# A change to a kernel

A Trainium2 kernel in raw Bass. Each change is traced through the code before it is run; then its result is given, and at the end why.

## The inputs

From the reference program:

~~~python
kernel_name = 'mk_decoder_preln_d1_seqx_r4_e38f59'
~~~

The reference program's inputs, by name, type and shape:

~~~text
x: float32 [2, 1024, 256]
ctx_1024: float32 [2, 154, 256]
mask_BxS2_ik0: int32 [2, 154]
L0_attn_norm_w: float32 [256]
L0_attn_in_w: float32 [1288, 256]
L0_attn_conv_w: float32 [768, 4]
L0_attn_conv_b: float32 [768]
L0_attn_dt_bias: float32 [8]
L0_attn_A_log: float32 [8]
L0_attn_D_param: float32 [8]
L0_attn_gnorm_w: float32 [512]
L0_attn_out_w: float32 [256, 512]
L0_attn_scorer_w1: float32 [64, 256]
L0_attn_scorer_w2: float32 [1, 64]
L0_attn_summ_w: float32 [64, 256]
L0_attn_q_w: float32 [64, 256]
L0_attn_k_w: float32 [64, 64]
L0_attn_v_w: float32 [256, 64]
L0_attn_gate_w: float32 [256, 512]
L0_xattn_q_w: float32 [256, 256]
L0_xattn_q_b: float32 [256]
L0_xattn_k_w: float32 [256, 256]
L0_xattn_k_b: float32 [256]
L0_xattn_v_w: float32 [256, 256]
L0_xattn_v_b: float32 [256]
L0_ffn_Wr: float32 [8, 256]
L0_ffn_br: float32 [8]
L0_ffn_W1: float32 [8, 1024, 256]
L0_ffn_b1: float32 [8, 1024]
L0_ffn_W2: float32 [8, 256, 1024]
L0_ffn_b2: float32 [8, 256]
~~~

## The kernel

This version passes the check below. Parts that the changes do not touch are left out, as marked.

~~~python
from contextlib import ExitStack
import numpy as np
import concourse.bass as bass
from concourse import mybir
F32 = mybir.dt.float32
I32 = mybir.dt.int32
BF16 = mybir.dt.bfloat16
ALU = mybir.AluOpType
ACT = mybir.ActivationFunctionType
AX = mybir.AxisListType.X
ds = bass.ds
P = 128
EPS = 1e-5
NEG = -1e30
B, T, D = 2, 1024, 256
NT = B * T // P
TB = T // P
KD = D // P
DI, NS, H, HP = 512, 128, 8, 64
TAPS = 4
NZ, NX = DI // P, (DI + 2 * NS) // P
# ... lines 22 to 24 left out
LK, XH, HD = 154, 16, 16
KT = 32
KM = LK - KT
GH, NG = 4, 4
NE, FF = 8, 1024
NFF = FF // P
NB = NT + NE - 1
# ... lines 32 to 54 left out
def at(name):
    return events_of(name).index(name) + 1
def build(nc, a, out):
    x_flat = a["x"].rearrange("b t d -> (b t) d")
    out_flat = out.rearrange("b t d -> (b t) d")
    with ExitStack() as ctx:
        def sb(name, shape, dt=F32):
            return ctx.enter_context(nc.sbuf_tensor(name, shape, dt))
# ... lines 63 to 67 left out
        dve_once, act_once, pool_once, pe_once = sem("dve_once"), sem("act_once"), sem("pool_once"), sem("pe_once")
# ... lines 69 to 74 left out
        pair = [ctx.enter_context(nc.psum_tensor(f"pair{i}", [P, 2, 512], F32)) for i in range(2)]
        bank = [pair[i // 2][:, i % 2, :] for i in range(4)]
# ... lines 77 to 80 left out
        ybuf = sb("ybuf", [P, NT * D])
# ... lines 82 to 118 left out
        assert place[0] <= 2 * NE * KD * FF
        ident = sb("ident", [P, P])
# ... lines 121 to 123 left out
        w_out = sb("w_out", [P, NZ, D])
# ... lines 125 to 145 left out
        w1 = arena[:, 0:NE * KD * FF].rearrange("p (e k f) -> p e k f", e=NE, k=KD)
        UP = NE * KD * FF
# ... lines 148 to 151 left out
        ctxT = cut([B, KD, LK])
        after_loads = place[0]
        X_WORDS = 2 * KD * NG * P + B * KD * P + B * NG * GH * LK + 2 * B * XH * (HD + 1)
# ... lines 155 to 174 left out
        assert place[0] <= 2 * NE * KD * FF
# ... lines 176 to 182 left out
        gate_w = sb("gate_w", [P, 2 * KD, D])
        prob_b = sb("prob_b", [P, XH * LK])
        q_mem = prob_b[0:SD, 0:B * T]
# ... lines 186 to 198 left out
        keys = cut([B, NG, GH * LK])
# ... lines 200 to 202 left out
        qT = cut([2, NG, P])
        assert place[0] + XH * LK <= 2 * NE * KD * FF
        prob_a = cut([XH * LK])
        prob = (prob_a, prob_b[:, :])
        prob_m = [v[:, 0:XH * KM].rearrange("p (h n) -> p h n", h=XH) for v in prob]
        prob_t = [v[:, XH * KM:].rearrange("p (h n) -> p h n", h=XH) for v in prob]
        probT = ybuf[:, 0:(XH + NG) * P].rearrange("p (h n) -> p h n", h=XH + NG)
        st4 = ybuf[:, (XH + NG) * P:(XH + NG) * P + 4 * D].rearrange("p (a d) -> p a d", a=4)
        head_o = ybuf[:, (XH + NG) * P + 2 * D:(XH + NG) * P + 4 * D].rearrange("p (a d) -> p a d", a=2)
        bias_rows = sb("bias_rows", [NG, 2, GH, 32])
        bias_cols = sb("bias_cols", [P, 2, NG])
        rows1 = w_out[0:1, :, :].rearrange("p k n -> p (k n)")
        mask_i = rows1[:, 0:B * LK].bitcast(I32)
        mask_row = rows1[:, B * LK:2 * B * LK]
        vb_row = rows1[:, 2 * B * LK:2 * B * LK + D]
        mask_sel = rows1[:, 2 * B * LK + D:2 * B * LK + D + P]
# ... lines 219 to 221 left out
        w2 = arena[:, NE * KD * FF:].rearrange("p (e f d) -> p e f d", e=NE, f=NFF)
        x2_rows = nc.dram_tensor("x2_rows", [B * T, D], F32, kind="Internal").ap()
        NOWHERE = 2 * B * T
        def parts(v, *shapes):
            at_, out_ = 0, []
            for shape in shapes:
                n = int(np.prod(shape))
                w = v[:, at_:at_ + n]
                if len(shape) == 2:
                    w = w.rearrange("p (a b) -> p a b", a=shape[0])
                if len(shape) == 3:
                    w = w.rearrange("p (a b c) -> p a b c", a=shape[0], b=shape[1])
                out_.append(w)
                at_ += n
            return out_
        g_flat = gate_w[:, :, :].rearrange("p k n -> p (k n)")
        b1_cols, w_route, br_row = parts(g_flat, [NE * NFF], [KD, NE], [NE])
        ints = g_flat[:, 512:].bitcast(I32)
        token_i, expert_i, desc_i, thr_i, blk_i, slot_i = parts(ints, [NT], [NB], [NE], [NB + 1], [NB], [P])
        logits, hot, slot_t, before, blocks_c, expert_c, desc, blk_n, first_blk, best, slot_f, expert_f = parts(
            w_out[:, :, :].rearrange("p k n -> p (k n)"), [NT, NE], [NT, NE], [NT, NE], [NT + 1, NE], [NE, NT], [NB, NE],
            [NE], [NB], [NE + 1], [NT], [NT], [NB])
        onepos, held, past = parts(ybuf[:, :], [NT, P], [NT, 3, NB], [NT, NB + 1])
        thr, token_f, slot_n, in_blk, found = parts(dts[:, :, :].rearrange("p a n -> p (a n)"), [NB + 1], [NT], [P], [NT], [3, NB])
        nowhere, = parts(dts[:, 4, :], [NB])
# ... lines 247 to 253 stand in the diff
        N_SMALL = 8
        @block.sync
        def _(sp):
            for q in range(4):
                sp.dma_start(xres[:, 4 * q:4 * q + 4, :],
                             x_flat[q * BLK:(q + 1) * BLK, :].rearrange("(t p) d -> p t d", p=P)
                             ).then_inc(S(f"x_loaded{q}"), 16)
            sp.dma_start(w_in, a["attn_in_wT"].rearrange("(k p) n -> p k n", p=P)).then_inc(S("w_loaded"), 16)
            sp.dma_start(w_out[:, :, :], a["attn_out_wT"].rearrange("(k p) n -> p k n", p=P)
# ... lines 263 to 265 left out
            def load_chunk(t, p, wait):
                first, used = (sp.snap(t * P), sp.snap(t - 1)) if wait else (t * P, 0)
                if wait:
                    sp.wait_ge(S("inter_mm"), used)
                sp.dma_start(xbc[:, p, :, :], xbcT[:, :, ds(first, P)]).then_inc(S(f"chunk_loaded{p}"), 16)
            load_chunk(0, 0, False)
            load_chunk(1, 1, False)
            with sp.Fori(1, NT // 2) as i:
# ... lines 274 to 297 left out
            for e in range(NE):
                sp.dma_start(w1[:, e, :, :], a["W1T"][e].rearrange("(k p) f -> p k f", p=P)).then_inc(S("w1_loaded"), 16)
            sp.wait_ge(S("gate_tanh"), 2 * NBLK)
            for dst, src in ((b1_cols, a["b1"]), (w_route, a["WrT"].rearrange("(k p) n -> p k n", p=P)),
# ... lines 302 to 307 left out
            for e in range(NE):
                sp.dma_start(w2[:, e, :, :], a["W2T"][e].rearrange("(f p) d -> p f d", p=P)).then_inc(S("w2_loaded"), 16)
            for e in range(NE):
                sp.dma_start(b2_rows[:, e, :], a["b2"][e].partition_broadcast(P)).then_inc(S("w2_loaded"), 16)
        @block.gpsimd
        def _(pool):
            pool.memset(ones[:, :], 1.0).then_inc(pool_once, reached("ones_set"))
            pool.memset(ident[:, :], 0.0).then_inc(pool_once, reached("mask_init"))
            pool.wait_ge(pool_once, at("ones_set"))
            pool.wait_ge(pool_once, at("mask_init"))
            pool.affine_select(out=ident[:, :], in_=ident[:, :], compare_op=ALU.not_equal, fill=1.0, base=0,
# ... lines 319 to 328 left out
            with pool.Fori(0, NBLK) as blk:
                for f in range(NXP):
# ... lines 331 to 333 left out
                    pool.tensor_tensor(xbcT[:, f, ds(blk * BLK, BLK)], tanh_c[:, f, :], conv[:, f, :], ALU.add
# ... lines 335 to 340 left out
            def make_seg(t, p, wait):
                if wait:
                    pool.wait_ge(S("seg_mm"), t - 1)
                pool.tensor_tensor(seg[:, p, :, :], tri_le[:, :].unsqueeze(1).broadcast_to([P, H, P]),
                                   heads(dta[:, ds(t * H, H)], P), ALU.mult).then_inc(S("seg_ready"), 1)
# ... lines 346 to 351 left out
            def decay_state(t):
# ... lines 353 to 355 left out
                pool.tensor_tensor(sv, sv, heads(dec[:, ds(t * H, H)], HP), ALU.mult).then_inc(S("state_decayed"), 1)
# ... lines 357 to 365 left out
            def step(t, p, first=False):
                make_seg(t + 2, p, True)
                make_m(t + 1, 1 - p)
                decay_state(t)
                if not first:
                    sum_squares(t - 1, 1 - p)
            step(0, 0, True)
            step(1, 1)
            with pool.Fori(1, NT // 2 - 1) as i:
                step(2 * i, 0)
                step(2 * i + 1, 1)
# ... lines 377 to 382 left out
            pool.iota(tile_i[:, :], pattern=[[0, B], [P, TB]], base=0, channel_multiplier=0)
            pool.iota(pos_i[:, :], pattern=[[1, POOL]], base=0, channel_multiplier=0).then_inc(pool_once, reached("pos_set"))
            with pool.Fori(0, NT // 2) as i:
# ... lines 386 to 405 left out
            for b in range(B):
                pool.tensor_copy(tail_ctx[:, b, :, :].rearrange("p k (r c) -> p k r c", c=KT),
                                 ctxT[:, b, :, KM:LK].unsqueeze(2).broadcast_to([P, KD, GH, KT])).then_inc(S("pads_ready"), 1)
            pool.memset(v_tail, 0.0).then_inc(S("pads_zero"), 1)
            pool.memset(v_main, 1.0).then_inc(S("pads_zero"), 1)
            pool.memset(keys, 0.0).then_inc(S("pads_zero"), 1)
# ... lines 412 to 418 left out
            pool.iota(blk_i, pattern=[[1, NB]], base=0, channel_multiplier=0).then_inc(pool_once, reached("counters_set"))
# ... lines 420 to 437 left out
            def store(n, p):
                pool.wait_ge(S("yo_ready"), n + 1)
# ... lines 440 to 449 left out
            pool.wait_ge(S("out_stored0"), 16 * (NB // 2 + 1))
            pool.wait_ge(S("out_stored1"), 16 * (NB // 2))
        @block.scalar
        def _(act):
# ... lines 454 to 463 left out
            act.activation(nrm[:, 0, :], mv[:, :, 1], ACT.Sqrt, bias=eps_col[:, :]).then_inc(act_once, reached("ln_sd"))
            act.wait_ge(dve_once, at("rms_var"))
            act.activation(nrm[:, 2, :], nrm[:, 1, :], ACT.Sqrt, bias=eps_col[:, :]).then_inc(act_once, reached("rms_sd"))
            for n in range(NT // 2):
                act.wait_ge(S("xn_turned"), n + 1)
                act.activation(featT[:, :, 2 * n * P:(2 * n + 2) * P].rearrange("p k (t n) -> p t k n", t=2),
                               bank[n % 4][:, :].rearrange("p (t k n) -> p t k n", t=2, k=KD), ACT.Copy).then_inc(S("xnT_ready"), 1)
# ... lines 471 to 474 left out
            act.activation(dt_exp, dt_exp, ACT.Ln, bias=1.0).then_inc(act_once, reached("dt_ln"))
# ... lines 476 to 480 left out
            with act.Fori(0, B) as b:
                with act.Fori(0, NBLK // B) as j:
# ... lines 483 to 487 left out
                    for f in range(NX):
# ... lines 489 to 492 left out
                        act.activation(raw[:, f, TAPS - 1:], bank[(NZ + f) % 5][:, :], ACT.Copy).then_inc(S("raw_ready"), 1)
# ... lines 494 to 519 left out
            def keep_out(t, first=False):
                act.wait_ge(S("out_mm"), t + 1)
                i = act.activation(y_tok[:, ds(t, 1), :].rearrange("p a d -> p (a d)"), bank[7][:, 0:D], ACT.Copy)
                if not first:
                    i = act.activation(ssq[:, 0, ds(t - 1, 1)], bank[7][:, D:D + 1], ACT.Copy)
# ... lines 525 to 529 left out
            def act_step(t, p, first=False):
                square(t - 1, 1 - p)
                decay_matrix(t + 1, 1 - p, True)
                keep_out(t - 1, first)
            act_step(1, 1, True)
            act_step(2, 0)
            with act.Fori(1, NT // 2 - 1) as i:
# ... lines 537 to 543 left out
            act.activation(ssq[:, 0, NT - 1:NT], bank[7][:, D:D + 1], ACT.Copy).then_inc(S("out_kept"), 1)
            act.wait_ge(S("out_kept"), NT + 1)
            act.activation(ssq[:, 1, :], ssq[:, 0, :], ACT.Sqrt, bias=eps_col[:, :], scale=1.0 / DI).then_inc(act_once, reached("gn_sd"))
# ... lines 547 to 549 left out
            for n in range(NT // 2):
                act.wait_ge(S("y_turned"), n + 1)
                act.activation(featT[:, :, 2 * n * P:(2 * n + 2) * P].rearrange("p k (t n) -> p t k n", t=2),
                               bank[n % 4][:, :].rearrange("p (t k n) -> p t k n", t=2, k=KD), ACT.Copy).then_inc(S("yT_ready"), 1)
# ... lines 554 to 557 left out
            for n in range(NBLK):
                act.wait_ge(S("q_mem_mm"), n + 1)
                act.activation(q_mem[:, n * BLK:(n + 1) * BLK], bank[n][0:SD, :], ACT.Copy).then_inc(S("q_mem_ready"), 1)
            for b in range(B):
                act.wait_ge(S("pool_tok_turned"), b + 1)
                act.activation(pool_tokT[:, b, :, :], mem_bank[b][0][:, 0:KD * POOL].rearrange("p (k n) -> p k n", k=KD), ACT.Copy
                               ).then_inc(S("pool_tokT_ready"), 1)
            for b in range(B):
                act.wait_ge(S("pool_mm"), b + 1)
                act.activation(poolT[0:SD, b, :], mem_bank[b][1][0:SD, 0:POOL], ACT.Copy).then_inc(S("poolT_ready"), 1)
            for b in range(B):
                act.wait_ge(S("key_mm"), b + 1)
                act.activation(keyT[0:SD, b, :], mem_bank[b][0][0:SD, 0:POOL], ACT.Copy, scale=0.25).then_inc(S("keyT_ready"), 1)
            def stage_q(n, first=False):
                if not first:
                    act.wait_ge(S("logit_mm"), n)
                act.activation(q_now[0:SD, :], q_mem[:, ds(n * BLK, BLK)], ACT.Copy).then_inc(S("q_now_ready"), 1)
# ... lines 575 to 578 left out
            def keep_retrieved(n):
                act.wait_ge(S("attn_turned"), n + 1)
                act.activation(attnT[0:POOL, :], bank[2][0:POOL, :], ACT.Copy).then_inc(S("attnT_ready"), 1)
                for m in range(KD):
                    act.wait_ge(S("ret_mm"), KD * n + m + 1)
                    act.activation(retT[:, m, :], bank[3 + m][:, :], ACT.Copy).then_inc(S("retT_ready"), 1)
# ... lines 585 to 590 left out
            with act.Fori(0, NBLK - 1) as n:
# ... lines 592 to 598 left out
            act.activation(nrm[:, 0, :], mv[:, :, 1], ACT.Sqrt, bias=eps_col[:, :]).then_inc(act_once, reached("ln2_sd"))
            act.wait_ge(dve_once, at("bias_cols_ready"))
            act.wait_ge(S("pads_zero"), 5)
            for b in range(B):
                for g in range(NG):
                    n = NG * b + g
                    act.wait_ge(S("keys_mm"), n + 1)
                    for h in range(GH):
                        r = slice(32 * h, 32 * h + 32)
                        i = act.activation(keys[r, b, g, h * LK:(h + 1) * LK], bank[3 + n % 2][r, 0:LK], ACT.Identity,
                                           bias=bias_cols[r, 1, g:g + 1], scale=0.25)
                    i.then_inc(S("keys_ready"), 1)
            for n in range(NT // 2):
                act.wait_ge(S("ln2_turned"), n + 1)
                act.activation(featT[:, :, 2 * n * P:(2 * n + 2) * P].rearrange("p k (t n) -> p t k n", t=2),
                               bank[n % 2][:, :].rearrange("p (t k n) -> p t k n", t=2, k=KD), ACT.Copy).then_inc(S("hT_ready"), 1)
            def keep_q(t, p):
                act.wait_ge(S("q_mm"), t + 1)
                for g in range(NG):
                    m = act.activation(qT[:, p, g, :], bank[5][:, g * P:(g + 1) * P], ACT.Identity, bias=bias_cols[:, 0, g:g + 1])
# ... lines 619 to 624 left out
            def keep_probT(t, g, waits=True):
                act.wait_ge(S("prob_turned"), (NG + 1) * t + g + 1)
                if waits:
                    act.wait_ge(S("pv_mm"), (NG + 1) * (t - 1) + g + 1)
                rows = KM if g < NG else P
                act.activation(probT[0:rows, GH * g:GH * (g + 1), :], bank[TURN_BANK[g]][0:rows, :].rearrange("p (h n) -> p h n", h=GH),
                               ACT.Copy).then_inc(S("probT_ready"), 1)
            keep_q(0, 0)
            def tile_step(t, p, now=True, before=True, waits=True, nxt=True):
                for g in range(NG):
                    if nxt and g == 1:
                        keep_q(t + 1, 1 - p)
                    if before:
                        keep_probT(t - 1, g, waits)
                    if before and g == NG - 1:
                        keep_probT(t - 1, NG, waits)
                    if now:
                        exp_scores(t, p, g)
            tile_step(0, 0, before=False)
            tile_step(1, 1, waits=False)
            with act.Fori(1, NT // 2 - 1) as i:
                for p in range(2):
                    tile_step(2 * i + p, p)
            tile_step(NT - 2, 0)
            tile_step(NT - 1, 1, nxt=False)
            tile_step(NT, 0, now=False, nxt=False)
            act.wait_ge(dve_once, at("ln3_var"))
            act.activation(nrm[:, 0, :], mv[:, :, 1], ACT.Sqrt, bias=eps_col[:, :]).then_inc(act_once, reached("ln3_sd"))
            for j in range(NT // GT):
                if j >= 2:
                    act.wait_ge(S("route_mm"), j - 1)
                for q in range(2):
                    act.wait_ge(S("x3_turned"), 2 * j + q + 1)
# ... lines 658 to 682 stand in the diff
            for q in range(4):
                dve.wait_ge(S(f"x_loaded{q}"), 16)
                for t in range(4 * q, 4 * q + 4):
                    dve.bn_stats(stats[:, t, :], xres[:, t, :]).then_inc(S("bn_done"), 1)
            for t in range(NT):
                dve.wait_ge(S("bn_done"), t + 1)
                dve.bn_aggr(mv[:, t, :], stats[:, t, :]).then_inc(S("ln_agg"), 1)
            dve.wait_ge(S("ln_agg"), NT)
# ... lines 691 to 723 left out
            for k in range(NZ):
                dve.tensor_scalar(w_out[:, k, :], w_out[:, k, :], gnorm_w[:, k:k + 1], None, ALU.mult
# ... lines 726 to 736 left out
            with dve.Fori(0, B) as b:
                dve.wait_ge(S("raw_used"), NX * (NBLK // B) * b)
                dve.memset(raw[:, :, 0:TAPS - 1], 0.0).then_inc(S("past_cleared"), 1)
                with dve.Fori(0, NBLK // B) as j:
                    dve.wait_ge(S("past_cleared"), b + 1)
                    blk = b * (NBLK // B) + j
                    for f in range(NZ):
                        dve.wait_ge(S("tanh_z_ready"), NZ * blk + f + 1)
                        dve.scalar_tensor_tensor(zsT[:, f, ds(blk * BLK, BLK)], tanh_z[:, f % 2, :], 1.0, bank[f % 5][:, :],
# ... lines 746 to 758 left out
                    for f in range(NXP, NX):
                        dve.wait_ge(S("tanh_c_ready"), NX * blk + f + 1)
                        dve.scalar_tensor_tensor(xbcT[:, f, ds(blk * BLK, BLK)], tanh_c[:, f, :], 1.0, conv[:, f, :],
# ... lines 762 to 773 left out
            dve.memset(th(ecum)[:, 0:NT:TB, :], 0.0).then_inc(dve_once, reached("first_cleared_1"))
            dve.memset(th(dec)[:, 0:NT:TB, :], 0.0).then_inc(dve_once, reached("first_cleared_2"))
# ... lines 776 to 781 left out
            def chunk_sides(t, p, wait):
# ... lines 783 to 790 left out
                for dst, col in ((xdt, dt_v), (xend, wend)):
                    dve.tensor_tensor(dst[:, p, :].rearrange("p (h n) -> p h n", h=H), xv, heads(col[:, ds(t * H, H)], HP),
# ... lines 793 to 797 left out
            def gate(t, p, wait):
# ... lines 799 to 802 left out
                dve.tensor_tensor(gated[:, p, :, :], bank[7][:, :].rearrange("p (k n) -> p k n", k=NZ),
                                  zsT[:, :, ds(t * P, P)], ALU.mult).then_inc(S("gated_ready"), 1)
            def sum_y(t, p, wait):
# ... lines 806 to 809 left out
                dve.tensor_tensor(yv.rearrange("p (h n) -> p h n", h=H), bank[4][:, :].rearrange("p (h n) -> p h n", h=H),
                                  heads(ecum[:, ds(t * H, H)], HP), ALU.mult).then_inc(S("y_part"), 1)
# ... lines 812 to 862 left out
            for b in range(B):
                dve.wait_ge(S("s_col_ready"), b)
                dve.tensor_tensor(junk.rearrange("p (t n) -> p t n", t=TB), sig[:, b * T:(b + 1) * T].rearrange("p (t n) -> p t n", t=TB),
                                  ident[:, :].unsqueeze(1).broadcast_to([P, TB, P]), ALU.mult).then_inc(S("memory_step"), 1)
# ... lines 867 to 871 left out
            for b in range(B):
                for k in range(TB):
# ... lines 874 to 877 left out
                    if k >= 2 or b:
                        dve.wait_ge(S("rank_cols"), (TB - 1) * b + max(k - 1, 0))
# ... lines 880 to 889 left out
            dve.wait_ge(S("rank_cols"), (TB - 1) * B)
# ... lines 891 to 918 left out
            def soften(n, first=False):
# ... lines 920 to 923 left out
                dve.tensor_tensor(logit, bank[1][:, 0:4 * 64].rearrange("p (i n) -> p i n", i=4)[:, :, 0:POOL],
                                  vbias[:, ds(b, 1), :].broadcast_to([P, 4, POOL]), ALU.add).then_inc(S("soften_step"), 1)
# ... lines 926 to 932 left out
                dve.tensor_copy(val_now[0:POOL, :], val[0:POOL, ds(b, 1), :].rearrange("p a d -> p (a d)")).then_inc(S("val_now_ready"), 1)
# ... lines 934 to 940 left out
            def add_retrieved(n):
# ... lines 942 to 953 left out
                for i in range(4):
                    dve.bn_stats(stats[:, ds(4 * n + i, 1), :], xres[:, ds(4 * n + i, 1), :]).then_inc(S("bn_done"), 1)
# ... lines 956 to 994 left out
            def shift_scores(t, p, g):
# ... lines 996 to 1005 left out
                dve.tensor_tensor(four(prob_t[p][:, h, :]), sc[:, :, :, KM:LK], mx4.broadcast_to([P, 2, 2, KT]), ALU.subtract
                                  ).then_inc(S("shifted"), 1)
            def row_stats(t):
                dve.wait_ge(S("x2_ready"), t + 1)
                dve.bn_stats(stats[:, ds(t, 1), :], xres[:, ds(t, 1), :]).then_inc(S("bn_done"), 1)
            def weigh(t, p, waits=True):
# ... lines 1012 to 1015 left out
                if waits:
# ... lines 1017 to 1019 left out
            def tile_step(t, p, now=True, before=True, waits=True):
                if now and before:
                    dve.wait_ge(S("prob_turned"), (NG + 1) * (t - 1))
                for g in range(NG):
                    if now:
                        shift_scores(t, p, g)
                    if before and g == 1:
                        weigh(t - 2, p, waits)
                if before and waits:
                    row_stats(t - 4)
            tile_step(0, 0, before=False)
            tile_step(1, 1, before=False)
            tile_step(2, 0, waits=False)
            tile_step(3, 1, waits=False)
            with dve.Fori(2, NT // 2) as i:
                for p in range(2):
                    tile_step(2 * i + p, p)
            tile_step(NT, 0, now=False)
            tile_step(NT + 1, 1, now=False)
# ... lines 1039 to 1049 left out
            def add_br(j):
                dve.wait_ge(S("route_mm"), j + 1)
                dve.tensor_tensor(logits[:, GT * j:GT * (j + 1), :], bank[4 + j % 2][:, 0:GT * NE].rearrange("p (t e) -> p t e", t=GT),
                                  br_row.unsqueeze(1).broadcast_to([P, GT, NE]), ALU.add).then_inc(S("logits_ready"), 1)
# ... lines 1054 to 1081 left out
            link(dve.tensor_tensor(hot, logits, along(best, NE), ALU.is_equal))
            link(dve.tensor_tensor(hot, hot, across(desc, NT), ALU.mult))
            link(dve.tensor_reduce(best, hot, AX, ALU.max))
            dve.tensor_tensor(hot, across(desc, NT), along(best, NE), ALU.is_equal).then_inc(S("hot_ready"), 1)
            link(dve.memset(before[:, 0, :], 0.0))
            dve.wait_ge(pe_once, at("count_mm_2"))
            tile_n = bank[5][:, 0:NT * NE].rearrange("p (t e) -> p t e", e=NE)
            for t in range(NT):
                link(dve.tensor_tensor(before[:, t + 1, :], before[:, t, :], tile_n[:, t, :], ALU.add))
            link(dve.tensor_tensor(blocks_c, along(before[:, NT, :], NT), across(thr[:, 0:NT], NE), ALU.is_gt))
            link(dve.memset(first_blk[:, 0:1], 0.0))
            link(dve.tensor_reduce(first_blk[:, 1:], blocks_c, AX, ALU.add))
            for e in range(1, NE):
                link(dve.tensor_tensor(first_blk[:, e + 1:e + 2], first_blk[:, e + 1:e + 2], first_blk[:, e:e + 1], ALU.add))
            link(dve.tensor_tensor(slot_t, bank[4][:, 0:NT * NE].rearrange("p (t e) -> p t e", e=NE), before[:, 0:NT, :], ALU.add))
            link(dve.scalar_tensor_tensor(slot_t, across(first_blk[:, 0:NE], NT), float(P), slot_t, ALU.mult, ALU.add))
# ... lines 1098 to 1100 left out
            link(dve.tensor_tensor(past, along(slot_f, NB + 1), across(thr, NT), ALU.is_ge))
            dve.tensor_reduce(in_blk, past[:, :, 1:], AX, ALU.add).then_inc(S("route_step"), 1)
            links[0] += 1
            link(dve.tensor_tensor(held[:, :, 0, :], past[:, :, 0:NB], past[:, :, 1:], ALU.subtract))
            link(dve.scalar_tensor_tensor(slot_f, in_blk, -float(P), slot_f, ALU.mult, ALU.add))
            for src, row in ((nrm[:, 5, :], 1), (nrm[:, 0, :], 2)):
                dve.tensor_tensor(held[:, :, row, :], held[:, :, 0, :], along(src, NB), ALU.mult).then_inc(S("route_step"), 1)
                links[0] += 1
            dve.wait_ge(S("route_step"), links[0])
            dve.tensor_tensor(held[:, :, 0, :], held[:, :, 0, :], along(token_f, NB), ALU.mult).then_inc(S("held_ready"), 1)
# ... lines 1111 to 1114 left out
            link(dve.tensor_copy(found, bank[7][:, 0:3 * NB].rearrange("p (a n) -> p a n", a=3)))
            link(dve.tensor_scalar(nowhere, found[:, 0, :], 0.0, float(NOWHERE), ALU.is_equal, ALU.mult))
            dve.tensor_scalar(take_i, found[:, 0, :], -1.0, 0.0, ALU.add, ALU.max).then_inc(S("route_step"), 1)
            links[0] += 1
            dve.scalar_tensor_tensor(put_i, found[:, 0, :], -1.0, nowhere, ALU.add, ALU.add).then_inc(S("route_step"), 1)
# ... lines 1120 to 1122 left out
            link(dve.tensor_tensor(expert_c, along(blk_n, NE), across(first_blk[:, 1:], NB), ALU.is_ge))
            link(dve.tensor_reduce(expert_f, expert_c, AX, ALU.add))
            dve.tensor_scalar(expert_i, expert_f, float(NE - 1), None, ALU.min).then_inc(dve_once, reached("block_expert_ready"))
            def keep_xs(n, p):
                dve.wait_ge(S("xs_turned"), n + 1)
                dve.tensor_copy(xsT[:, p, :, :], bank[6][:, 0:D].rearrange("p (k n) -> p k n", k=KD)).then_inc(S("xsT_ready"), 1)
            def norm_rows(n):
                dve.wait_ge(S(f"xs_loaded{n % XB}"), 16 * (n // XB + 1))
                if n >= 2:
# ... lines 1132 to 1145 stand in the diff
                                  ).then_inc(S("yo_part"), 1)
                if n + 2 < NB:
                    keep_xs(n + 2, p)
                if n + 3 < NB:
# ... lines 1150 to 1164 stand in the diff
            def turn_group(j):
                for q in range(GT):
                    t = GT * j + q
                    pe.wait_ge(S("xn_ready"), t + 1)
                    if t % 2 == 0 and t >= 2 * 4:
                        pe.wait_ge(S("xnT_ready"), t // 2 - 3)
                    for k in range(KD):
                        m = pe.transpose(bank[(t // 2) % 4][:, (t % 2) * D + k * P:(t % 2) * D + (k + 1) * P],
                                         xn[:, q, k * P:(k + 1) * P], ident[:, :])
# ... lines 1174 to 1193 left out
            def project(blk, first=False):
                for f in range(NZ + NX):
# ... lines 1196 to 1199 left out
                    elif not first:
                        pe.wait_ge(S("raw_ready"), NX * blk - 4 + f)
                    for k in range(KD):
                        m = pe.matmul(bank[f % 5][:, :], w_in[:, k, f * P:(f + 1) * P], featT[:, k, ds(blk * BLK, BLK)],
# ... lines 1204 to 1206 left out
            with pe.Fori(1, NBLK) as blk:
# ... lines 1208 to 1214 left out
            def turn(t, p, wait):
# ... lines 1216 to 1218 left out
                for k in range(NZ):
                    pe.transpose(bank[0][:, k * P:(k + 1) * P], xbc[:, p, k, :], ident[:, :])
                pe.transpose(bank[1][:, 0:P], xbc[:, p, NZ, :], ident[:, :])
# ... lines 1222 to 1230 left out
            def transpose_y(t, p, wait):
# ... lines 1232 to 1234 left out
                for k in range(NZ):
                    m = pe.transpose(bank[7][:, k * P:(k + 1) * P], y_in[:, p, k * P:(k + 1) * P], ident[:, :])
# ... lines 1237 to 1250 left out
            def project_out(t, p, first=False):
                pe.wait_ge(S("gated_ready"), t + 1)
                for k in range(NZ):
                    m = pe.matmul(bank[7][:, 0:D], gated[:, p, k, :], w_out[:, k, :], start=(k == 0), stop=(k == NZ - 1))
                if first:
# ... lines 1256 to 1271 left out
            with pe.Fori(1, NT // 2 - 1) as i:
# ... lines 1273 to 1281 left out
            def turn_y(j):
                for t in range(GT * j, GT * (j + 1)):
# ... lines 1284 to 1286 left out
                    for k in range(KD):
                        m = pe.transpose(bank[(t // 2) % 4][:, (t % 2) * D + k * P:(t % 2) * D + (k + 1) * P],
                                         y_tok[:, t, k * P:(k + 1) * P], ident[:, :])
# ... lines 1290 to 1322 left out
            for b in range(B):
                for k in range(TB - 1):
                    pe.wait_ge(S("rank_counted"), 2 * (b * TB + k) + 1)
                    for j in range(k + 1, TB):
                        m = pe.matmul(bank[7][:, b * TB + j:b * TB + j + 1], greater[:, k % 2, j * P:(j + 1) * P], ones_bf[:, 0:1],
# ... lines 1328 to 1333 left out
            for b in range(B):
                pe.wait_ge(S("onehot_ready"), b + 1)
                for k in range(TB):
                    pe.matmul(mem_bank[b][1][0:POOL, 0:D], onehot[:, b * TB + k, :], y_tok[:, b * TB + k, :], start=(k == 0), stop=(k == TB - 1))
                for k in range(TB):
                    m = pe.matmul(mem_bank[b][2][:, 0:POOL], ones[:, :], onehot[:, b * TB + k, :], start=(k == 0), stop=(k == TB - 1))
# ... lines 1340 to 1342 left out
            for b in range(B):
                pe.wait_ge(S("pool_tok_ready"), b + 1)
                for k in range(KD):
                    m = pe.transpose(mem_bank[b][0][:, k * POOL:(k + 1) * POOL], pool_tok[0:POOL, b, k * P:(k + 1) * P], ident[0:POOL, 0:POOL])
# ... lines 1347 to 1357 left out
            def logits_of(n):
                b = n // (T // BLK)
                pe.wait_ge(S("q_now_ready"), n + 1)
                for i in range(4):
                    m = pe.matmul(bank[1][:, i * 64:i * 64 + POOL], q_now[0:SD, i * P:(i + 1) * P],
                                  keyT[0:SD, ds(b, 1), :].rearrange("p a n -> p (a n)"), start=True, stop=True)
                m.then_inc(S("logit_mm"), 1)
            def gate(n, m_, ks):
                for k in ks:
                    side = featT[:, k, ds(n * BLK, BLK)] if k < KD else retT[:, k - KD, :]
                    m = pe.matmul(bank[5 + m_][:, :], gate_w[:, k, m_ * P:(m_ + 1) * P], side, start=(k == 0), stop=(k == 2 * KD - 1))
                return m
            def retrieve(n, nxt=True):
                pe.wait_ge(S("attn_ready"), n + 1)
                gate(n, 0, range(KD))
                for i in range(4):
                    m = pe.transpose(bank[2][0:POOL, i * P:(i + 1) * P], logit[:, i, :], ident[:, :])
# ... lines 1375 to 1380 left out
                if nxt:
# ... lines 1382 to 1386 left out
                for m_ in range(2):
                    pe.wait_ge(S("upd_ready"), KD * n + KD)
                    for i in range(2):
                        for k in range(KD):
                            m = pe.transpose(bank[7 * (1 - m_)][:, (2 * i + k) * P:(2 * i + k + 1) * P],
                                             upd[:, k, (2 * m_ + i) * P:(2 * m_ + i + 1) * P], ident[:, :])
# ... lines 1393 to 1396 left out
            with pe.Fori(0, NBLK - 1) as n:
# ... lines 1398 to 1401 left out
            for n in range(2):
                m = pe.transpose(bank[2][:, n * NG:(n + 1) * NG], bias_rows[:, n, :, :].rearrange("g h c -> g (h c)"), ident[0:NG, 0:NG])
# ... lines 1404 to 1406 left out
            for b in range(B):
                for g in range(NG):
# ... lines 1409 to 1411 left out
                    for k in range(KD):
                        pe.matmul(bank[3 + n % 2][:, 0:LK], wk_pad[:, k, g * P:(g + 1) * P], ctxT[:, b, k, :], start=(k == 0), stop=False)
                    pe.matmul(bank[3 + n % 2][:, 0:LK], mask_sel[:, :], mask_row[:, b * LK:(b + 1) * LK], start=False, stop=True
# ... lines 1415 to 1422 left out
            for t in range(NT):
                pe.wait_ge(S("ln2_ready"), t + 1)
                if t % 2 == 0 and t >= 4:
                    pe.wait_ge(S("hT_ready"), t // 2 - 1)
                for k in range(KD):
                    m = pe.transpose(bank[(t // 2) % 2][:, (t % 2) * D + k * P:(t % 2) * D + (k + 1) * P],
                                     st4[:, t % GT, k * P:(k + 1) * P], ident[:, :])
                if t % 2:
                    m.then_inc(S("ln2_turned"), 1)
            pe.wait_ge(S("hT_ready"), NT // 2)
# ... lines 1433 to 1439 stand in the diff
            def queries(t):
                for g in range(NG):
                    for k in range(KD):
# ... lines 1443 to 1457 stand in the diff
                    pe.wait_ge(S("prob_ready"), NG * t + g + 1)
                if waits or g >= 1:
                    pe.wait_ge(S("probT_ready"), (NG + 1) * t + (-1, 1, 0, 2, 3)[g])
                for h in range(GH):
                    if g < NG:
                        m = pe.transpose(bank[TURN_BANK[g]][0:KM, h * P:(h + 1) * P], prob_m[p][:, GH * g + h, :], ident[:, :])
                    else:
                        m = pe.transpose(bank[TURN_BANK[g]][:, h * P:(h + 1) * P],
                                         prob_t[p][:, GH * h:GH * (h + 1), :].rearrange("p h n -> p (h n)"), ident[:, :])
                m.then_inc(S("prob_turned"), 1)
            def weigh_main(t, p, g, waits):
                pe.wait_ge(S("probT_ready"), (NG + 1) * t + g + 1)
                if g == 0 and waits:
                    pe.wait_ge(S("head_o_ready"), t - 1)
                for h in range(GH):
                    hh = GH * g + h
                    m = pe.matmul(bank[6 + p][:, hh * W:(hh + 1) * W], probT[0:KM, hh, :],
                                  vm_of[0:KM, ds((t // TB) * XH + hh, 1), :].rearrange("p a n -> p (a n)"), start=(hh == 0), stop=False,
                                  skip_group_check=True)
                m.then_inc(S("pv_mm"), 1)
            def weigh_tail(t, p):
                pe.wait_ge(S("probT_ready"), (NG + 1) * (t + 1))
                for g in range(NG):
                    m = pe.matmul(bank[6 + p][:, g * GH * W:(g + 1) * GH * W], probT[:, XH + g, :],
# ... lines 1482 to 1491 stand in the diff
                        queries(t + 1)
                    if before:
                        if nxt and g == 2:
                            pe.wait_ge(S("qT_ready"), t + 2)
                        turn_probs(t - 1, 1 - p, g, turn_waits)
                    if before2 and g == 0:
                        weigh_main(t - 2, p, NG - 1, pv_waits)
                        weigh_tail(t - 2, p)
                    if before and g:
                        weigh_main(t - 1, 1 - p, g - 1, pv_waits)
                if before:
                    turn_probs(t - 1, 1 - p, NG, turn_waits)
            queries(0)
            pe.wait_ge(S("qT_ready"), 1)
            tile_step(0, 0, before=False, before2=False, score_waits=False)
            pe.wait_ge(S("qT_ready"), 2)
# ... lines 1508 to 1518 stand in the diff
            pe.wait_ge(S("head_o_ready"), NT)
            pe.wait_ge(S("route_w_loaded"), 16 * 3)
            def turn_group(j):
                for q in range(GT):
                    pe.wait_ge(S("x3_ready"), GT * j + q + 1)
                    if j >= 2 and q == 0:
                        pe.wait_ge(S("x3T_ready"), 2 * (j - 1))
                    for k in range(KD):
                        m = pe.transpose(bank[2 * (j % 2) + q // 2][:, (q % 2) * D + k * P:(q % 2) * D + (k + 1) * P],
                                         st4[:, q, k * P:(k + 1) * P], ident[:, :])
                    if q % 2:
                        m.then_inc(S("x3_turned"), 1)
            def route_group(j):
# ... lines 1532 to 1534 left out
                for q in range(GT):
                    for k in range(KD):
                        m = pe.matmul(bank[4 + j % 2][:, q * NE:(q + 1) * NE], x3T[j % 2][:, q, k, :], w_route[:, k, :],
# ... lines 1538 to 1546 left out
            pe.matmul(bank[4][:, 0:NT * NE], tri_le[:, :], hot_flat, start=True, stop=True).then_inc(pe_once, reached("count_mm_1"))
            pe.matmul(bank[5][:, 0:NT * NE], ones[:, :], hot_flat, start=True, stop=True).then_inc(pe_once, reached("count_mm_2"))
            pe.wait_ge(S("held_ready"), 1)
            for t in range(NT):
                if t % GT == 0:
                    pe.wait_ge(S("onepos_ready"), t // GT + 1)
                m = pe.matmul(bank[7][:, 0:3 * NB], onepos[:, t, :], held[:, t, :, :].rearrange("p a n -> p (a n)"),
                              start=(t == 0), stop=(t == NT - 1))
            m.then_inc(pe_once, reached("found_mm"))
            pe.wait_ge(dve_once, at("block_expert_ready"))
            def turn_rows(n, p):
                pe.wait_ge(S("x3_rows"), n + 1)
                pe.wait_ge(S("xsT_ready"), n)
                for k in range(KD):
# ... lines 1561 to 1611 stand in the diff
        return np.ascontiguousarray(v.transpose(*axes) if axes else v)
    def cols(v, *shape):
        return c(v.reshape(-1, P, *shape), 1, 0, *range(2, 2 + len(shape)))
    return {
        "x": c(g["x"]), "ctxT": c(g["ctx_1024"], 0, 2, 1), "mask": c(g["mask_BxS2_ik0"]),
        "attn_norm_w": cols(g["L0_attn_norm_w"]), "attn_in_wT": c(g["L0_attn_in_w"], 1, 0),
        "attn_conv_w": cols(g["L0_attn_conv_w"], TAPS), "attn_conv_b": cols(g["L0_attn_conv_b"]),
        "attn_dt_bias": c(g["L0_attn_dt_bias"]), "attn_A_log": c(g["L0_attn_A_log"]),
# ... lines 1620 to 1627 left out
        "W1T": c(g["L0_ffn_W1"], 0, 2, 1), "b1": c(g["L0_ffn_b1"].reshape(NE * NFF, P), 1, 0),
# ... lines 1629 to 1639 left out
~~~

## The check

Each version is built for the chip and then run in the instruction-level simulator with its race detector on. The run must end, and the outputs must be finite and agree with the reference within bounds. A version can fail by a data race, a semaphore race, a deadlock, NaN or inf, wrong values, a read of memory that it has not written, or a refusal by the build. The simulator fills memory that was never written with NaN and refuses most reads of bytes that still belong to an earlier tile. The race detector takes semaphore waits and drains, with what follows from them, as order. Queue order serves between TensorE's matmuls and transposes, except in the row-tile case below; on another engine it does not order a compute instruction's write after an earlier compute instruction's read, whatever the distance. It also counts as data races, when nothing orders them, two engines on one PSUM bank and 32-partition quadrant, reads included; two matmuls from different row tiles of one tiling mode into one bank and quadrant; and two Pool instructions in which different Q7 cores both read or both write the same 16 partitions, the cores being counted from each operand's start partition. A wait on an engine's compute instruction covers its earlier compute instructions. Most reads of SBUF or PSUM bytes last written under another tensor's name are refused, padding included.

## Change 1, to the kernel above

~~~diff
--- before.py
+++ after.py
@@ -247,7 +247,8 @@
         take_i, put_i = parts(dts[:, 5, :].bitcast(I32), [NB], [NB])
         (xsT,) = parts(ybuf[:, (XH + NG) * P + 4 * D:], [2, KD, P])
         x3T = [ybuf[:, i * GT * D:(i + 1) * GT * D].rearrange("p (t k n) -> p t k n", t=GT, k=KD) for i in range(2)]
-        hid_e, hidT = parts(prob_b[:, :], [FF], [NFF, P])
+        (hidT,) = parts(prob_b[:, :], [2, NFF, P])
+        w1_now = [[ybuf[:, 0:FF], ybuf[:, FF:2 * FF]], [ybuf[:, 2 * FF:3 * FF], w_out[:, :, :].rearrange("p k n -> p (k n)")]]
         b2_rows, xs, x3n, yo = parts(featT[:, :, :].rearrange("p k n -> p (k n)"), [NE, D], [XB, D], [2, D], [2, D])
         block = ctx.enter_context(nc.Block())
         S = sem
@@ -658,25 +659,36 @@
                     act.activation(x3T[j % 2][:, 2 * q:2 * q + 2, :, :],
                                    bank[2 * (j % 2) + q][:, :].rearrange("p (t k n) -> p t k n", t=2, k=KD), ACT.Copy
                                    ).then_inc(S("x3T_ready"), 1)
-            def keep_hidden(n):
-                for f in range(2):
-                    act.wait_ge(S("up_mm"), 2 * n + f + 1)
-                    if f == 0:
-                        act.wait_ge(S("h_turned"), 2 * n)
-                    act.activation(hid_e[:, f * 512:(f + 1) * 512], bank[f][:, :], ACT.Copy).then_inc(S("h_kept"), 1)
-            def relu_half(n):
+            def relu_half(n, p, used=True):
                 e = act.value_load(expert_i[0:1, ds(n, 1)], min_val=0, max_val=NE - 1)
-                act.wait_ge(S("h_turned"), 2 * n + 2)
-                act.wait_ge(S("down_mm"), n)
+                act.wait_ge(S("up_mm"), 2 * n + 2)
+                if used:
+                    act.wait_ge(S("down_mm"), n - 1)
                 for f in range(4, 8):
-                    i = act.activation(hidT[:, f, :], bank[3][:, (f - 4) * P:(f - 3) * P], ACT.Relu, bias=b1_cols[:, ds(e * NFF + f, 1)])
+                    i = act.activation(hidT[:, p, f, :], bank[2 * p + 1][:, (f - 4) * P:(f - 3) * P], ACT.Relu, bias=b1_cols[:, ds(e * NFF + f, 1)])
                 i.then_inc(S("hT_half_b"), 1)
+            def stage_up(n, p, used=True):
+                e = act.value_load(expert_i[0:1, ds(n, 1)], min_val=0, max_val=NE - 1)
+                if used:
+                    act.wait_ge(S("up_mm"), 2 * (n - 1))
+                act.activation(w1_now[1][p], w1[:, ds(e, 1), 1, :].rearrange("p a f -> p (a f)"), ACT.Copy).then_inc(S("w1_now_b"), 1)
             act.wait_ge(dve_once, at("block_expert_ready"))
-            keep_hidden(0)
-            with act.Fori(0, NB - 1) as n:
-                relu_half(n)
-                keep_hidden(n + 1)
-            relu_half(NB - 1)
+            act.wait_ge(S("w1_loaded"), 16 * NE)
+            stage_up(0, 0, False)
+            stage_up(1, 1, False)
+            relu_half(0, 0, False)
+            stage_up(2, 0)
+            relu_half(1, 1, False)
+            stage_up(3, 1)
+            with act.Fori(1, NB // 2 - 1) as i:
+                for p in range(2):
+                    n = 2 * i + p
+                    relu_half(n, p)
+                    stage_up(n + 2, p)
+            relu_half(NB - 3, 0)
+            stage_up(NB - 1, 0)
+            relu_half(NB - 2, 1)
+            relu_half(NB - 1, 0)
         @block.vector
         def _(dve):
             dve.memset(eps_col[:, :], EPS).then_inc(dve_once, reached("eps_set"))
@@ -1132,14 +1144,23 @@
                     dve.wait_ge(S("xs_turned"), n - 1)
                 dve.tensor_scalar(x3n[:, n % 2, :], xs[:, n % XB, :], found[:, 1, n:n + 1], found[:, 2, n:n + 1], ALU.subtract, ALU.mult
                                   ).then_inc(S("x3_rows"), 1)
-            def relu_and_add(n, p):
+            def relu_half(n):
                 e = dve.value_load(expert_i[0:1, n:n + 1], min_val=0, max_val=NE - 1)
-                dve.wait_ge(S("h_turned"), 2 * n + 1)
-                if n:
-                    dve.wait_ge(S("down_mm"), n)
+                p = n % 2
+                dve.wait_ge(S("up_mm"), 2 * n + 1)
+                if n >= 2:
+                    dve.wait_ge(S("down_mm"), n - 1)
                 for f in range(4):
-                    i = dve.tensor_scalar(hidT[:, f, :], bank[2][:, f * P:(f + 1) * P], b1_cols[:, ds(e * NFF + f, 1)], 0.0, ALU.add, ALU.max)
+                    i = dve.tensor_scalar(hidT[:, p, f, :], bank[2 * p][:, f * P:(f + 1) * P], b1_cols[:, ds(e * NFF + f, 1)], 0.0, ALU.add, ALU.max)
                 i.then_inc(S("hT_half_a"), 1)
+            def stage_up(n):
+                e = dve.value_load(expert_i[0:1, n:n + 1], min_val=0, max_val=NE - 1)
+                if n >= 2:
+                    dve.wait_ge(S("up_mm"), 2 * (n - 1))
+                dve.tensor_copy(w1_now[0][n % 2], w1[:, ds(e, 1), 0, :].rearrange("p a f -> p (a f)")).then_inc(S("w1_now_a"), 1)
+            def finish(n):
+                e = dve.value_load(expert_i[0:1, n:n + 1], min_val=0, max_val=NE - 1)
+                p = n % 2
                 if n >= 2:
                     dve.wait_ge(S(f"out_stored{p}"), 8 * (n - p))
                 dve.tensor_tensor(yo[:, p, :], xs[:, n % XB, :], b2_rows[:, ds(e, 1), :].rearrange("p a d -> p (a d)"), ALU.add
@@ -1150,15 +1171,24 @@
                     norm_rows(n + 3)
                 dve.wait_ge(S("yo_part"), n + 1)
                 dve.wait_ge(S("down_mm"), n + 1)
-                dve.tensor_tensor(yo[:, p, :], yo[:, p, :], bank[4][:, 0:D], ALU.add).then_inc(S("yo_ready"), 1)
+                dve.tensor_tensor(yo[:, p, :], yo[:, p, :], bank[4 + p][:, 0:D], ALU.add).then_inc(S("yo_ready"), 1)
+            dve.wait_ge(S("w1_loaded"), 16 * NE)
+            stage_up(0)
+            stage_up(1)
             for n in range(2):
                 norm_rows(n)
-            dve.wait_ge(S("w2_loaded"), 16 * 2 * NE)
             keep_xs(0, 0)
             norm_rows(2)
             keep_xs(1, 1)
+            dve.wait_ge(S("w2_loaded"), 16 * 2 * NE)
+            relu_half(0)
+            stage_up(2)
             for n in range(NB):
-                relu_and_add(n, n % 2)
+                if n + 1 < NB:
+                    relu_half(n + 1)
+                if n + 3 < NB:
+                    stage_up(n + 3)
+                finish(n)
         @block.tensor
         def _(pe):
             pe.wait_ge(pool_once, at("masks_set_3"))
@@ -1433,7 +1463,6 @@
             pe.wait_ge(S("keys_ready"), B * NG)
             pe.wait_ge(S("v_main_ready"), B)
             pe.wait_ge(S("v_tail_ready"), B)
-            keys_of = keys.rearrange("p b g n -> p (b g) n")
             vt_of = v_tail.rearrange("p b g n -> p (b g) n")
             vm_of = v_main.rearrange("p b h n -> p (b h) n")
             W = HD + 1
@@ -1443,15 +1472,15 @@
                         m = pe.matmul(bank[5][:, g * P:(g + 1) * P], wq_pad[:, k, g * P:(g + 1) * P], featT[:, k, ds(t * P, P)],
                                       start=(k == 0), stop=(k == KD - 1))
                 m.then_inc(S("q_mm"), 1)
-            def scores(t, p, g, waits):
+            def scores(t, p, g, waits, b):
                 if waits:
                     pe.wait_ge(S("shifted"), NG * t + g - 1)
                 if g == 0:
                     pe.wait_ge(S("qT_ready"), t + 1)
                 for j in range(2):
-                    m = pe.matmul(pair[g % 2][:, j, 0:2 * LK], qT[:, p, g, :],
-                                  keys_of[:, :, 2 * j * LK:(2 * j + 2) * LK][:, ds((t // TB) * NG + g, 1), :].rearrange("p a n -> p (a n)"),
-                                  start=True, stop=True)
+                    r = slice(64 * j, 64 * j + 64)
+                    m = pe.matmul(pair[g % 2][:, j, 0:2 * LK], qT[r, p, g, :],
+                                  keys[r, b, g, 2 * j * LK:(2 * j + 2) * LK], start=True, stop=True)
                 m.then_inc(S("score_x_mm"), 1)
             def turn_probs(t, p, g, waits):
                 if g < NG:
@@ -1482,10 +1511,10 @@
                                   vt_of[:, ds((t // TB) * NG + g, 1), :].rearrange("p a n -> p (a n)"), start=False, stop=True,
                                   skip_group_check=True)
                 m.then_inc(S("pv_mm"), 1)
-            def tile_step(t, p, now=True, before=True, before2=True, score_waits=True, turn_waits=True, pv_waits=True, nxt=True):
+            def tile_step(t, p, b=0, now=True, before=True, before2=True, score_waits=True, turn_waits=True, pv_waits=True, nxt=True):
                 for g in range(NG):
                     if now:
-                        scores(t, p, g, score_waits or g > 1)
+                        scores(t, p, g, score_waits or g > 1, b)
                     if nxt and g == 1:
                         if before and turn_waits:
                             pe.wait_ge(S("probT_ready"), (NG + 1) * (t - 1))
@@ -1508,11 +1537,12 @@
             tile_step(1, 1, before2=False, turn_waits=False, pv_waits=False)
             tile_step(2, 0, pv_waits=False)
             tile_step(3, 1)
-            with pe.Fori(2, NT // 2 - 1) as i:
-                for p in range(2):
-                    tile_step(2 * i + p, p)
-            tile_step(NT - 2, 0)
-            tile_step(NT - 1, 1, nxt=False)
+            for b, first, last in ((0, 2, TB // 2), (1, TB // 2, NT // 2 - 1)):
+                with pe.Fori(first, last) as i:
+                    for p in range(2):
+                        tile_step(2 * i + p, p, b)
+            tile_step(NT - 2, 0, B - 1)
+            tile_step(NT - 1, 1, B - 1, nxt=False)
             tile_step(NT, 0, now=False, nxt=False)
             weigh_main(NT - 1, 1, NG - 1, True)
             weigh_tail(NT - 1, 1)
@@ -1561,51 +1591,43 @@
                     m = pe.transpose(bank[6][:, k * P:(k + 1) * P], x3n[:, p, k * P:(k + 1) * P], ident[:, :])
                 m.then_inc(S("xs_turned"), 1)
             def up(n, p):
+                pe.wait_ge(S("xsT_ready"), n + 1)
+                pe.wait_ge(S("w1_now_a"), n + 1)
+                pe.wait_ge(S("w1_now_b"), n + 1)
+                for half in range(2):
+                    for f in range(4):
+                        for k in range(KD):
+                            m = pe.matmul(bank[2 * p + half][:, f * P:(f + 1) * P], w1_now[k][p][:, (4 * half + f) * P:(4 * half + f + 1) * P],
+                                          xsT[:, p, k, :], start=(k == 0), stop=(k == KD - 1))
+                    m.then_inc(S("up_mm"), 1)
+            def down(n, p, used=True):
                 e = pe.value_load(expert_i[0:1, ds(n, 1)], min_val=0, max_val=NE - 1)
-                pe.wait_ge(S("xsT_ready"), n + 1)
-                pe.wait_ge(S("h_kept"), 2 * n)
-                for f in range(2):
-                    for k in range(KD):
-                        m = pe.matmul(bank[f][:, :], xsT[:, p, k, :], w1_of[:, ds(e * KD + k, 1), f * 512:(f + 1) * 512].rearrange("p a n -> p (a n)"),
-                                      start=(k == 0), stop=(k == KD - 1))
-                    m.then_inc(S("up_mm"), 1)
-            def turn_hidden(n):
-                for half in range(2):
-                    pe.wait_ge(S("h_kept"), 2 * n + half + 1)
-                    pe.wait_ge(S("hT_half_a" if half == 0 else "hT_half_b"), n)
-                    for f in range(4):
-                        m = pe.transpose(bank[2 + half][:, f * P:(f + 1) * P], hid_e[:, (4 * half + f) * P:(4 * half + f + 1) * P], ident[:, :])
-                    m.then_inc(S("h_turned"), 1)
-            def down(n):
-                e = pe.value_load(expert_i[0:1, ds(n, 1)], min_val=0, max_val=NE - 1)
-                pe.wait_ge(S("yo_ready"), n)
+                if used:
+                    pe.wait_ge(S("yo_ready"), n - 1)
                 for f in range(NFF):
                     if f % 4 == 0:
                         pe.wait_ge(S("hT_half_a" if f == 0 else "hT_half_b"), n + 1)
-                    m = pe.matmul(bank[4][:, 0:D], hidT[:, f, :], w2_of[:, ds(e * NFF + f, 1), :].rearrange("p a n -> p (a n)"),
+                    m = pe.matmul(bank[4 + p][:, 0:D], hidT[:, p, f, :], w2_of[:, ds(e * NFF + f, 1), :].rearrange("p a n -> p (a n)"),
                                   start=(f == 0), stop=(f == NFF - 1))
                 m.then_inc(S("down_mm"), 1)
-            w1_of = w1.rearrange("p e k f -> p (e k) f")
             w2_of = w2.rearrange("p e f d -> p (e f) d")
-            pe.wait_ge(S("w1_loaded"), 16 * NE)
             turn_rows(0, 0)
+            turn_rows(1, 1)
             up(0, 0)
             pe.wait_ge(S("w2_loaded"), 16 * 2 * NE)
-            turn_rows(1, 1)
-            def step(n, p):
-                turn_hidden(n)
+            def step(n, p, used=True):
                 up(n + 1, 1 - p)
                 turn_rows(n + 2, p)
-                down(n)
-            with pe.Fori(0, NB // 2 - 1) as i:
+                down(n, p, used)
+            step(0, 0, False)
+            step(1, 1, False)
+            with pe.Fori(1, NB // 2 - 1) as i:
                 step(2 * i, 0)
                 step(2 * i + 1, 1)
             step(NB - 3, 0)
-            turn_hidden(NB - 2)
             up(NB - 1, 0)
-            down(NB - 2)
-            turn_hidden(NB - 1)
-            down(NB - 1)
+            down(NB - 2, 1)
+            down(NB - 1, 0)
 def layouts(inputs):
     g = {k: np.asarray(v) for k, v in inputs.items()}
     def c(v, *axes):
~~~

### Trace

1. The hunks in order, with NB = 16 + 8 - 1 = 23.
   - Views: `hid_e` goes. `hidT` becomes [2, 8, 128], and `w1_now` names three 1024-word parts of `ybuf` plus all of `w_out`.
   - ScalarE: `keep_hidden` goes. `relu_half(n, p)` reads bank 2p+1, and `stage_up` copies the k=1 half of W1 and increments `w1_now_b`.
   - VectorE: `relu_and_add` splits into `relu_half` (bank 2p), `stage_up` (`w1_now_a`) and `finish` (bank 4+p). Start order: wait `w1_loaded`, then `stage_up(0)`, `stage_up(1)`.
   - TensorE attention: `scores` contracts 64 rows per j and takes a static `b`. The loop is split at TB.
   - TensorE experts: `up` writes hidT-oriented results, `turn_hidden` goes, `down` uses bank 4+p, and its waits are loosened.

2. View sizes. `hidT` needs 2·8·128 = 2048 words and `prob_b` has 16·154 = 2464. `w1_now` takes `ybuf` 0..3072, while `xsT` starts at 2560 + 1024 = 3584, so there is no overlap. `w_out` flat is 4·256 = 1024 = FF. Shapes hold.

3. What did those bytes hold before? `ybuf` 0..2048 is `onepos`, 2048..3152 is `held`, and 3152.. is `past`. `w_out` holds the routing scratch. `onepos` and `held` are read by the matmuls that raise `found_mm`, and VectorE later consumes bank 7 for `found`. ScalarE overwrites `held` and `w_out` only after `act.wait_ge(dve_once, at("block_expert_ready"))`, which covers VectorE's earlier reads of `expert_f`, `expert_c` and `first_blk`. `found`, needed later by `norm_rows`, lies in `dts`. The wait for `found_mm` itself is in lines left out, so that one link is taken from the consumption of bank 7.

4. ScalarE trips. Stages 0, 1, 2, 3 are peeled; the loop i = 1..9 runs n = 2..19 with `stage_up` 4..21; then relu 20, stage 22, relu 21, relu 22. `stage_up(n)` waits `up_mm` ≥ 2(n-1), which is up(n-2) complete, the last reader of that slot. `relu_half(n)` waits `down_mm` ≥ n-1, which is down(n-2), the last reader of its `hidT` slot. Counts are consistent.

5. VectorE's first instructions after routing. The writer is `dve.tensor_scalar(expert_i, expert_f, ...).then_inc(dve_once, reached("block_expert_ready"))`. Next come only function definitions, then `dve.wait_ge(S("w1_loaded"), 16 * NE)` and `stage_up(0)`, whose first line is `e = dve.value_load(expert_i[0:1, n:n + 1], ...)`. Does any wait order that read after the write? `w1_loaded` is raised by sync DMAs issued ahead of the wait on `gate_tanh` and the routing-weight loads, so it says nothing about `expert_i`. `stage_up(0)` takes no other wait before the load.

6. Did the former order have a wait? Yes, indirectly: the first VectorE `value_load` sat in `relu_and_add(0)`, after `keep_xs(0, 0)`, which waits `xs_turned` ≥ 1. TensorE raises that only after `pe.wait_ge(dve_once, at("block_expert_ready"))`. The new code puts the load ahead of `keep_xs`, so that path is lost. TensorE and ScalarE both still wait on `block_expert_ready`; VectorE does not.

7. Could same-engine order close it? The Trainium skill states that a same-engine read after write on VectorE is not made safe by the per-op drain, and wants a semaphore. It also says that the sequencer waits only for earlier instructions to be dispatched, not completed, which bears directly on a register load. The kernel itself chains VectorE results through `link` and the `route_step` counter, and the last write of `expert_i` is outside that chain. No line printed closes this: a read of `expert_i` is unordered with its write. A stale word there could also select a wrong expert or leave the 0..7 bounds.

8. Attention. Head h fills rows 32h..32h+32 and columns h·LK..(h+1)·LK of `keys`, the rest being zero, so rows 64j..64j+64 hold every nonzero of columns 2j·LK..(2j+2)·LK. The product is unchanged. j = 0 and j = 1 are different row tiles, but `pair[g % 2][:, j, ...]` is a different bank for each, and the same j always returns to the same bank. Width is 308 ≤ 512.

9. Batch index. Peeled t = 0..3 use b = 0; Fori(2, 4) gives t = 4..7 with b = 0; Fori(4, 7) gives t = 8..13 with b = 1; 14 and 15 get B - 1 = 1. This matches t // 8.

10. TensorE experts. step 0 and 1, loop n = 2..19, step(20), up(22), down(21), down(22): each block has one up and one down. up(n) rewrites banks 2p, 2p+1 after down(n-2) waited `hT_half_a` and `hT_half_b` ≥ n-1, so both relus of n-2 are finished. down(n) waits `yo_ready` ≥ n-1, freeing bank 4+p. Start: turn_rows(1) waits `xsT_ready` ≥ 1 and `x3_rows` ≥ 2, both raised by VectorE before it needs `xs_turned` 2. VectorE's `relu_half(1)` waits up(1), which needs `xsT_ready` 2 and stages 0 and 1, all issued earlier. No cycle appears.

11. Weighing. Scores, banks, slot reuse and loop counts hold. The first unmatched access is the VectorE load of `expert_i` in `stage_up(0)`, present on every schedule because no wait between write and load orders the load after the write. A wrong expert number would be its consequence. The remaining doubt is whether `value_load` itself drains the engine, which no line shows. The forecast is a data race on `expert_i`.

Verdict before the run: it fails with a data race (chance of passing: 21 in 100).

### Result

The version failed with a data race.

~~~text
RaceCondition: Single-core race (core 0)
READ(gate_w) without proper synchronization with prior op WRITE(gate_w) which is DVE instruction #896, but this READ is only synchronized with DVE instructions through #895.
Prior Instruction I-3118 : DVE TensorScalarPtr wait:S[route_step]>=48 out=[dt.int32@gate_w_set+528:[[1024, 128], [1, 23]]] in=[dt.float32@w_out_set+904:[[1024, 128], [1, 23]], 7] op0=AluOpType.min reverse0=False op1=AluOpType.bypass reverse1=False apply_transpose=False is_tensor_scalar_addr=False is_scalar_tensor_tensor=False is_tensor_tensor_scan=False negate_second_output=False  update:S[dve_once]++1
Current Instruction I-3121 : DVE TensorLoad wait:S[w1_loaded]>=128 out=[R[DVE_tmp_load_gate_w_3120]] in=[dt.int32@gate_w_set+528:[[1024, 1], [1, 1]]] 
~~~

## Trying a fix

Step 5 found it: I-3118, DVE #896, is the `expert_i` write and I-3121 is `stage_up(0)`'s load, synchronized only through #895; `S[w1_loaded]>=128` does not cover #896. VectorE must wait for `block_expert_ready` before its first load, as TensorE and ScalarE do.

~~~diff
--- before.py
+++ after.py
@@ -1173,4 +1173,5 @@
                 dve.wait_ge(S("down_mm"), n + 1)
                 dve.tensor_tensor(yo[:, p, :], yo[:, p, :], bank[4 + p][:, 0:D], ALU.add).then_inc(S("yo_ready"), 1)
+            dve.wait_ge(dve_once, at("block_expert_ready"))
             dve.wait_ge(S("w1_loaded"), 16 * NE)
             stage_up(0)
~~~

The wait takes the count that I-3118 itself raises, so it orders the write before every later VectorE `value_load`, and it needs nothing issued later, so it cannot deadlock. No count or space changes. The printed expert handshakes balance for all 23 blocks. The run stopped before that pipeline, so a second fault there, above all in the reuse of `ybuf` and `w_out` behind left-out lines, remains the risk; passing is still likelier. Chance of passing: 84 in 100.

The patched version passed the check.

The run confirms the added order and raised no second fault; the patched version was not run on a chip. The patch cures the race, since the awaited count comes from the completion of the `expert_i` write. It keeps the whole change and gives up no valid overlap, since the first W1 copy needs the expert number that this write produces. No other printed place needs mending: ScalarE and TensorE already had this wait.

## Why change 1 failed

The rule is the checker's and that of the Trainium skill's page on VectorE: a read that comes directly after a write on VectorE is not ordered by the queue, and a semaphore wait that follows from the write orders it. The checker also takes a drain as order. Before the change the wait on `xs_turned` in `keep_xs(0, 0)` supplied it by way of TensorE. The page measured stale reads of operands on trn2, not a register load, so a stale expert number on a chip is possible, not shown.

The trace in hindsight. The forecast was right, and by the right cause. Steps 5 and 6 decided it. The 23 blocks, the start of `xsT` at 3584, the 2048 of 2464 words, the 308 columns, the loop n = 2..19 and the wait thresholds recount correctly.

One clause of step 8 is false: the same j does not always return to the same bank. `pair[g % 2][:, j, ...]` puts j = 0 in banks 0 and 2 and j = 1 in banks 1 and 3, by the parity of g. The conclusion stands, because `scores` writes no bank with both values of j.

Step 3 rested on left-out lines for the `found_mm` wait. Step 11's doubt, whether `value_load` drains the engine, is settled for the checker: the load does not count as ordered after the write. The patched version keeps the rest of the change and passed, which agrees with the checks of banks, slots and row tiles in steps 4 and 8 to 10, though no run tested those hunks alone.

To carry over. When a register load, or any other read, moves earlier on the engine that wrote its bytes, look for a semaphore wait or a drain that still orders it after that write, and trace indirect waits through other engines that the old position supplied.
